# A change to a kernel

A Trainium2 kernel in raw Bass. Each change is traced through the code before it is run; then its result is given, and at the end why.

## The inputs

From the reference program:

~~~python
kernel_name = 'mk_recurrent_d1_jaxref_r8_fd75f4'
~~~

The reference program's inputs, by name, type and shape:

~~~text
L0_attn_hidden: float32 [2, 1024, 128]
L0_attn_norm1_w: float32 [128]
L0_attn_norm2_w: float32 [128]
L0_attn_g_wq: float32 [128, 128]
L0_attn_g_kv_down: float32 [128, 32]
L0_attn_g_k_up: float32 [32, 32]
L0_attn_g_v_up: float32 [32, 32]
L0_attn_g_wo: float32 [128, 128]
L0_attn_l_wq: float32 [128, 128]
L0_attn_l_wk: float32 [128, 32]
L0_attn_l_wv: float32 [128, 32]
L0_attn_l_wo: float32 [128, 128]
L0_ffn_router_weight: float32 [8, 128]
L0_ffn_router_bias: float32 [8]
L0_ffn_gate_up_proj: float32 [8, 512, 128]
L0_ffn_gate_up_proj_bias: float32 [8, 512]
L0_ffn_down_proj: float32 [8, 128, 256]
L0_ffn_down_proj_bias: float32 [8, 128]
~~~

## The kernel

This version passes the check below. Parts that the changes do not touch are left out, as marked.

~~~python
import concourse.bass as bass
from concourse import mybir
from contextlib import ExitStack
B, S, D = 2, 1024, 128
T = S // 128
H, KVH, HD = 16, 4, 8
J = H // KVH
WIN = 32
E, I = 8, 256
TOPK = 4
LIMIT, ALPHA = 7.0, 1.702
LN_EPS, RMS_EPS = 1e-5, 1e-6
HEADS = H + KVH
QK = HEADS * HD
PROJ = QK + KVH * HD
PARTS = 4
QKSCALE = 64.0
EXP_SCALE = 1.0 / (QKSCALE * QKSCALE * HD ** 0.5)
MAGIC = float(0x5F3759DF)
CH = 512
NCH = S // CH
IT = I // 128
WSCALE = 32.0
ACC = WSCALE * WSCALE
HU = NCH * E * IT
UNITS = [(b, t, kt) for b in range(B) for t in range(T) for kt in [t] + list(range(t))]
NU, NG = len(UNITS), len(UNITS) // B
ENDS = {u: UNITS[u][0] * T + UNITS[u][1] for u in range(NU) if u + 1 == NU or UNITS[u + 1][:2] != UNITS[u][:2]}
TURNS = {}
for end, tile in sorted(ENDS.items()):
    TURNS[max([end + 2] + [step + 2 for step in TURNS])] = tile
STAGES = [(b, ph) for ph in ("g", "l") for b in range(B)]
HT = T // 2
HH = HT * HEADS
LJ = 5 * T - 1
NQ, NR, NL = 11, 5, 5
NW = (4 * E + 2 * E) // 4
NGUW = E
def local_job(t, k):
    return 5 * t + k - (1 if t > 0 else 0)
def schedule():
    def spread(main, side):
        out, at = [], 0
        for i, m in enumerate(main):
            to = (i + 1) * len(side) // len(main)
            out += [m] + side[at:to]
            at = to
        return out
    def Q(qh, ks=range(NQ)):
        return [("Q", qh, k) for k in ks]
    def R(b):
        return [("R", b, k) for k in range(NR)]
    def G(lo, hi):
        return [("G", u) for u in range(lo, hi)]
    def result(b):
        return [("O", b * NCH + c) for c in range(NCH)]
    steps = []
    weights = [("W", n) for n in range(NW + 1)]
    steps += Q(0, range(3)) + spread(Q(0, range(3, NQ)), weights)
    steps += Q(1, range(2))
    steps += spread(G(-1, 9), Q(1, range(2, NQ)))
    steps += spread(G(9, NG), R(0) + Q(2) + Q(3))
    steps += spread(G(NG, NU), R(1) + Q(4) + Q(5))
    fills = []
    for n in range(B * HU + 2):
        fills += [("F", n, 0), ("F", n, 1)]
        g, r = divmod(n - 2, E * IT)
        if n >= 2 and r == E * IT - 1:
            fills += [("Y", g, 0), ("Y", g, 1)]
    local = [[("L", t, k) for k in range(NL)] for t in range(B * T + 1)]
    first = spread(sum(local[:T], []), Q(6) + Q(7))
    others = G(NU, NU + 4) + first + local[T] + result(0) + sum(local[T + 1:], [])
    steps += spread(fills, others)
    steps += result(B - 1)
    return steps
def gated_attention_moe_kernel(nc, hidden, n1, n2, g_wq, g_kvd, g_ku, g_vu, g_wo, l_wq, l_wk, l_wv, l_wo,
                               r_w, r_b, gu_w, gu_b, dn_w, dn_b, c32, c16, out):
    fp32, fp16, i32 = mybir.dt.float32, mybir.dt.float16, mybir.dt.int32
    ALU = mybir.AluOpType
    ACT = mybir.ActivationFunctionType
    AXX = mybir.AxisListType.X
    SCHEDULE = schedule()
    ctx = ExitStack()
    with ctx:
        def sb(name, shape, dt=fp32):
            return ctx.enter_context(nc.sbuf_tensor(name, shape, dt))
        def sem(name):
            return ctx.enter_context(nc.semaphore(name))
# ... lines 89 to 123 left out
        msq = sb("msq", [128, HH])
        rn = sb("rn", [128, HH])
        stk = sb("stk", [128, HH, PARTS, HD], fp16)
        qT = sb("qT", [128, B, T, J * 128], fp16)
        kz = sb("kz", [128, B, KVH, S], fp16)
        v = sb("v", [128, B, T, KVH, 32])
        P = sb("P", [128, 3, KVH * 512])
        Pp = sb("Pp", [128, 2, 512])
        oT = sb("oT", [128, 2, 512])
        on = sb("on", [128, 2, 128])
        onT = sb("onT", [128, 2, 128])
        rec = sb("rec", [128, 2, H])
        lg = sb("lg", [128, T, E])
        pair_gt = sb("pair_gt", [128, T * E * E])
        pair_eq = sb("pair_eq", [128, T * E * E])
        rank = sb("rank", [128, T * E])
        cw = sb("cw", [128, T, E])
        mx = sb("mx", [128, 2, T])
        wT = sb("wT", [E, B, S])
        wb = sb("wb", [128, E, CH])
        gate = sb("gate", [128, 2, CH])
        sig = sb("sig", [128, 2, CH])
        up = sb("up", [128, 2, CH])
        aw = sb("aw", [128, 2, CH])
        yT = sb("yT", [128, CH])
# ... lines 149 to 152 left out
        ps = ctx.enter_context(nc.psum_tensor("ps", [128, 4096], fp32))
        def bank(i, n=1):
            return ps[:, i * 512:(i + n) * 512]
        PAIR = [bank(0, 2), bank(4, 2)]
        OB = [bank(2), bank(6)]
        M = bank(3)
        SIDE = bank(7)
        LS, LO = bank(0), bank(2)
        RING = [bank(4), bank(5), bank(6)]
        Y = bank(7)
        def q_banks(qh):
            if qh == 0:
                return [bank(0), bank(1), bank(2), bank(3), bank(0), bank(1), bank(2)]
            return [SIDE if qh < 6 else bank(1)] * 7
        w_dram = nc.dram_tensor("combine_rows", [B, E, S], fp32, kind="Internal").ap()
# ... lines 168 to 192 left out
        s_qTs = sem("qT_written")
        s_lg = sem("logits_done")
        s_lgs = sem("logits_written")
        s_lx = sem("logits_shifted")
        s_le = sem("logits_exp")
        s_cw = sem("combine_done")
        s_wtp = sem("combine_transposed")
        s_wts = sem("wT_written")
        s_wst = sem("combine_stored")
# ... lines 202 to 220 left out
        s_gm = sem("gate_limited")
        s_th = sem("tanh_done")
# ... lines 223 to 235 left out
        def _(sp):
            def load_x(b, h):
                sp.dma_start(xs[:, b, h * HT:(h + 1) * HT, :],
                             hidden[b, h * HT * 128:(h + 1) * HT * 128, :].rearrange("(t p) d -> p t d", p=128)).then_inc(s_x[2 * b + h], 16)
            load_x(0, 0)
            for dst, src in ((kvd[:, :], g_kvd), (k32[:, :], c32), (kvu[:, 0:32], g_ku), (kvu[:, 32:64], g_vu),
                             (norm_w["g"][:, :], n1.rearrange("(p o) -> p o", o=1)), (wq_in["g"][:, :], g_wq),
                             (rw_in[:, :], r_w), (rb[:, :], r_b.rearrange("(o e) -> o e", o=1).to_broadcast([128, E]))):
                sp.dma_start(dst, src).then_inc(s_prep, 16)
            load_x(0, 1)
            for dst, src in ((gub_in[:, :], gu_b.rearrange("e (m j) -> (e m) j", j=128)), (dnb[:, :], dn_b),
                             (gu_in, gu_w.rearrange("e (m j) d -> j (e m) d", j=128)),
                             (dn_in, dn_w.rearrange("e d i -> d e i"))):
                sp.dma_start(dst, src).then_inc(s_ffn, 16)
            for dst, src in ((k16[:, :], c16), (norm_w["l"][:, :], n2.rearrange("(p o) -> p o", o=1)), (wo["g"][:, :], g_wo),
                             (wq_in["l"][:, :], l_wq), (wkv_in[:, 0:32], l_wk), (wkv_in[:, 32:64], l_wv), (wo["l"][:, :], l_wo)):
                sp.dma_start(dst, src).then_inc(s_att, 16)
            for b in range(1, B):
                for h in range(2):
                    load_x(b, h)
            for b in range(B):
                sp.wait_ge(s_wts, 2 * (b + 1))
                sp.dma_start(w_dram[b, :, :], wT[:, b, :]).then_inc(s_wst, 16)
            for g in range(B * NCH):
                b, c = divmod(g, NCH)
                sp.wait_ge(s_wst, 16 * (b + 1) if B == 1 else 16 * B)
                for half in range(2):
                    if g > 0:
                        sp.wait_ge(s_aw, (g - 1) * E * IT + (half + 1) * E * IT // 2)
                    es = slice(half * E // 2, (half + 1) * E // 2)
                    sp.dma_start(wb[:, es, :], w_dram[b, es, c * CH:(c + 1) * CH].rearrange("(o e) s -> o e s", o=1)
                                 .to_broadcast([128, E // 2, CH])).then_inc(s_wb[half], 16)
                done = [g - NCH, g - NCH + 1] if c == 0 and g > 0 else [g - 1, g] if g == B * NCH - 1 else []
                for r in done:
                    sp.wait_ge(s_out, r + 1)
                    rb_, rc = divmod(r, NCH)
                    sp.dma_start(out[rb_, rc * CH:(rc + 1) * CH, :].rearrange("(t p) d -> p t d", p=128),
                                 ys[:, rc * CH // 128:(rc + 1) * CH // 128, :]).then_inc(s_st, 16)
            sp.wait_ge(s_st, B * NCH * 16)
        @block.tensor
        def _(pe):
# ... lines 277 to 281 left out
            def weights(n):
# ... lines 283 to 286 left out
                if n >= NW:
                    return
                if n >= 3:
                    pe.wait_ge(s_te, n - 2)
                    if n - 3 < NGUW:
                        pe.wait_ge(s_tl, n - 2)
                for i in range(4):
                    m = 4 * n + i
                    src = gu_in[:, m, :] if m < 4 * E else dn_in[:, (m - 4 * E) // IT, ((m - 4 * E) % IT) * 128:((m - 4 * E) % IT + 1) * 128]
                    last = nc.tensor.transpose(RING[n % 3][:, i * 128:(i + 1) * 128], src, ident)
                last.then_inc(s_tp, 1)
            def qkv(qh, k):
                q, h = divmod(qh, 2)
                b, ph = STAGES[q]
                XT, PR0, PR1, LG, KT, QT0, QT1 = q_banks(qh)
                if k == 2:
                    if ph == "g":
                        pe.wait_ge(s_xn, qh + 1)
                    else:
                        pe.wait_ge(s_x1, b * T + (h + 1) * HT)
                    if qh > 0:
                        pe.wait_ge(s_qTs, 2 * qh)
                    if qh == 1:
                        pe.wait_ge(s_pe_, 6)
                    if qh in (4, 2):
                        pe.wait_ge(s_wts, qh)
                    if qh == 6:
                        pe.wait_ge(s_ex, 2 * NU)
                    for i in range(HT):
                        last = nc.tensor.transpose(XT[:, i * 128:(i + 1) * 128], x[:, b, h * HT + i, :], ident)
                    last.then_inc(s_xtp, 1)
                if k == 3 or k == 4:
                    i = k - 3
                    if k == 3:
                        pe.wait_ge(s_xts, qh + 1)
                        if qh == 0:
                            pe.wait_ge(s_pe_, 4)
                        if qh == 4:
                            pe.wait_ge(s_pe_, 7)
                    else:
                        pe.wait_ge(s_pev, 2 * qh + 1)
                    for j in range(2):
# ... lines 329 to 337 left out
                def turn(dst, t, head):
                    return nc.tensor.transpose(dst, stk[:, t * HEADS + head:t * HEADS + head + KVH, :, :].rearrange("p a b d -> p (a b d)"),
                                               k16[:, :])
                if k == 8:
# ... lines 342 to 347 left out
                if k == 9 or k == 10:
                    i = k - 9
                    if qh > 0:
                        pe.wait_ge(*((s_kTs, qh + 1) if i == 0 else (s_qTs, 2 * qh + 1)))
                    for a in range(2):
                        for j in range(J):
                            at = a * 512 + j * 128
                            last = turn((QT0, QT1)[i].bitcast(fp16)[:, at:at + 128], 2 * i + a, j * KVH)
                    last.then_inc(s_qt, 1)
            def router(b, k):
                if k >= 3:
                    i = k - 3
                    if i == 0:
                        pe.wait_ge(s_cw, b + 1)
                        pe.wait_ge(s_qTs, 4 * b + 4)
                    else:
                        pe.wait_ge(s_wts, 2 * b + 1)
                    for j in range(HT):
                        last = nc.tensor.transpose(SIDE[0:E, j * 128:(j + 1) * 128], cw[:, i * HT + j, :], ident)
                    last.then_inc(s_wtp, 1)
            def scores(u, part):
                b, t, kt = UNITS[u]
                if kt == t and t in (0, HT) and part == 0:
                    pe.wait_ge(s_kTs, 2 * b + 1 + t // HT)
                    pe.wait_ge(s_qTs, 2 * (2 * b + 1 + t // HT))
                if u == 0 and part == 1:
                    pe.wait_ge(s_te, NW)
                    pe.wait_ge(s_tl, NGUW)
                if u > 0:
                    pe.wait_ge(s_ex, 2 * u + part - 1)
                for c in (2 * part, 2 * part + 1):
                    last = nc.tensor.matmul(PAIR[part][:, (c % 2) * 512:(c % 2 + 1) * 512], kz[:, b, c, kt * 128:(kt + 1) * 128],
                                            qT[:, b, t, :], start=True, stop=True)
                last.then_inc(s_sc, 1)
# ... lines 382 to 394 left out
            def o_transpose(p):
                if p > 0:
                    pe.wait_ge(s_x1, p)
                pe.wait_ge(s_o, p + 1)
                for j in range(J):
                    last = nc.tensor.transpose(M[:, j * 128:(j + 1) * 128], oT[:, p % 2, j * 128:(j + 1) * 128], ident)
                last.then_inc(s_ot, 1)
            def on_transpose(p):
                pe.wait_ge(s_on, p + 1)
                nc.tensor.transpose(M[:, 0:128], on[:, p % 2, :], ident).then_inc(s_ont, 1)
            def project_out(p):
                pe.wait_ge(s_ons, p + 1)
                nc.tensor.matmul(M[:, 128:256], onT[:, p % 2, :], wo["g" if p < B * T else "l"][:, :], start=True, stop=True).then_inc(s_wo, 1)
            def global_step(u):
                if u - 2 in TURNS:
                    project_out(TURNS[u - 2])
                if u + 1 < NU:
                    scores(u + 1, 0)
                if u - 1 in TURNS:
                    on_transpose(TURNS[u - 1])
                if 0 <= u - 1 < NU:
                    pv(u - 1)
                if u in TURNS:
                    o_transpose(TURNS[u])
                if u + 1 < NU:
                    scores(u + 1, 1)
            def local_scores(lt, k):
                b, t = divmod(lt, T)
                n = b * LJ + local_job(t, k)
                if n == 0:
                    pe.wait_ge(s_ex, 2 * NU)
                else:
                    pe.wait_ge(s_lex, n)
                if k == 0 and t in (0, HT):
                    qh = 2 * (B + b) + t // HT
                    pe.wait_ge(s_kTs, qh + 1)
                    pe.wait_ge(s_qTs, 2 * qh + 2)
                if k < 4:
                    last = nc.tensor.matmul(LS, kz[:, b, k, t * 128:(t + 1) * 128], qT[:, b, t, :], start=True, stop=True)
# ... lines 434 to 439 left out
            def local_pv(lt):
                b, t = divmod(lt, T)
                pe.wait_ge(s_o, B * T + lt)
                pe.wait_ge(s_lmk, b * LJ + local_job(t, 4 if t else 3) + 1)
                for c in range(KVH):
                    last = nc.tensor.matmul(LO[32 * c:32 * c + 32, :], v[:, b, t, c, :], P[:, lt % 3, c * 512:(c + 1) * 512],
                                            start=True, stop=t == 0)
                if t > 0:
                    for c in range(KVH):
                        last = nc.tensor.matmul(LO[32 * c:32 * c + 32, :].rearrange("p (j q) -> p j q", q=128)[:, :, 0:WIN],
                                                v[:, b, t - 1, c, :], Pp[:, lt % 2, c * 128:(c + 1) * 128], start=False, stop=True)
                last.then_inc(s_lpv, 1)
# ... lines 452 to 464 left out
            def ffn(n, part):
                g, r = divmod(n, E * IT)
                e, i = divmod(r, IT)
                b, x0 = g // NCH, (g % NCH) * CH
                def hidden(quarter, m, done):
                    if m >= 3:
                        pe.wait_ge(s_gs if (m - 3) % 2 == 0 else s_us, (m - 3) // 2 + 1)
                    for w, src in ((guh, xh), (guh, xl), (gul, xh)):
                        last = nc.tensor.matmul(RING[m % 3], w[:, 4 * e + quarter, :], src[:, b, x0:x0 + CH],
                                                start=(w, src) == (guh, xh), stop=w is gul)
                    last.then_inc(done, 1)
                if n == 0 and part == 0:
                    pe.wait_ge(s_ex, 2 * NU)
                if n % HU == 0 and n < B * HU and part == 0:
                    pe.wait_ge(s_xl, 2 * b + 2)
                    pe.wait_ge(s_xh, 2 * b + 2)
                if n < B * HU and part == 0:
                    if n == 1:
                        pe.wait_ge(s_o, B * T)
                    hidden(i, 2 * n, s_g)
                if n < B * HU and part == 1:
                    hidden(IT + i, 2 * n + 1, s_u)
                if n >= 2 and part == 1:
                    g, r = divmod(n - 2, E * IT)
                    if r == 0 and g > 0:
                        pe.wait_ge(s_yd, g)
                    if n == 2:
                        pe.wait_ge(s_qTs, 12)
                    pe.wait_ge(s_aw, n - 1)
                    nc.tensor.matmul(Y, dnT[:, r, :], aw[:, n % 2, :], start=r == 0, stop=False).then_inc(s_dn, 1)
                    if r == E * IT - 1:
                        c = g % NCH
                        nc.tensor.matmul(Y, dnb[:, :], wT[:, g // NCH, c * CH:(c + 1) * CH], start=False, stop=True).then_inc(s_y, 1)
            def y_back(g, k):
                if k == 1:
                    pe.wait_ge(s_ys, g + 1)
                    for i in range(CH // 128):
                        last = nc.tensor.transpose(Y[:, i * 128:(i + 1) * 128], yT[:, i * 128:(i + 1) * 128], ident)
                    last.then_inc(s_yt, 1)
            steps = {"Q": qkv, "R": router, "G": global_step, "L": local_step, "F": ffn, "Y": y_back, "W": weights}
            for kind, *args in SCHEDULE:
                if kind in steps:
                    steps[kind](*args)
        @block.scalar
        def _(act):
            def weights(n):
                if n >= NW:
                    return
                act.wait_ge(s_tp, n + 1)
                if n < NGUW:
                    nc.scalar.activation(guh[:, 4 * n:4 * n + 4, :].rearrange("p a b -> p (a b)"), RING[n % 3], ACT.Copy,
                                         scale=WSCALE).then_inc(s_te, 1)
                else:
                    m = 4 * (n - NGUW)
                    nc.scalar.activation(dnT[:, m:m + 4, :].rearrange("p a b -> p (a b)"), RING[n % 3], ACT.Copy,
                                         scale=0.5).then_inc(s_te, 1)
            def qkv(qh, k):
                q, h = divmod(qh, 2)
                b, ph = STAGES[q]
                banks = q_banks(qh)
                if k == 2:
                    act.wait_ge(s_xtp, qh + 1)
                    if qh > 0:
                        act.wait_ge(s_prj, 2 * qh)
                        act.wait_ge(s_lg, min(qh, 2 * B))
                        act.wait_ge(s_xl, min(qh, 2 * B))
                    nc.scalar.activation(xT[:, :], banks[0], ACT.Copy).then_inc(s_xts, 1)
                if k == 3 and ph == "g":
                    act.wait_ge(s_xts, qh + 1)
                    nc.scalar.activation(xh[:, b, h * HT * 128:(h + 1) * HT * 128], xT[:, :], ACT.Copy, scale=WSCALE).then_inc(s_xh, 1)
                if k in (9, 10) and qh in (0, 6, 7):
                    i = k - 9
                    act.wait_ge(s_qt, 2 * qh + i + 1)
                    if qh == 6:
                        act.wait_ge(s_pv, NU)
                    t = h * HT + 2 * i
                    nc.scalar.activation(qT[:, b, t:t + 2, :].rearrange("p a b -> p (a b)"), banks[5 + i].bitcast(fp16),
                                         ACT.Copy).then_inc(s_qTs, 1)
            def router(b, k):
                if k == 1:
                    act.wait_ge(s_lx, b + 1)
                    if b > 0:
                        act.wait_ge(s_wts, 2 * b)
                    nc.scalar.activation(cw[:, :, :], lg[:, :, :], ACT.Exp).then_inc(s_le, 1)
            def global_step(u):
                if 0 <= u < NU:
                    for part in range(2):
                        act.wait_ge(s_sc, 2 * u + part + 1)
                        if part == 0 and u >= 3:
                            act.wait_ge(s_pv, u - 2)
                        nc.scalar.activation(P[:, u % 3, part * 1024:(part + 1) * 1024], PAIR[part], ACT.Exp,
                                             scale=EXP_SCALE).then_inc(s_ex, 1)
            def local_step(lt, k):
                if lt < B * T and (k < 4 or lt % T):
                    b, t = divmod(lt, T)
                    if lt == 0 and k == 0:
                        act.wait_ge(s_pv, NU)
                    if lt >= 3 and k == 0:
                        act.wait_ge(s_lpv, lt - 2)
                    act.wait_ge(s_lsc, b * LJ + local_job(t, k) + 1)
                    if k < 4:
                        nc.scalar.activation(P[:, lt % 3, k * 512:(k + 1) * 512], LS, ACT.Exp, scale=EXP_SCALE).then_inc(s_lex, 1)
                    else:
                        nc.scalar.activation(Pp[128 - WIN:128, lt % 2, :], LS[128 - WIN:128, :], ACT.Exp,
                                             scale=EXP_SCALE).then_inc(s_lex, 1)
                if lt > 0 and k == 1:
                    p = B * T + lt - 1
                    act.wait_ge(s_lpv, lt)
                    act.wait_ge(s_ot, p - 1)
                    nc.scalar.activation(oT[:, p % 2, :], LO, ACT.Copy).then_inc(s_o, 1)
            def ffn(n, part):
                if n >= B * HU:
                    return
                e, i = (n // IT) % E, n % IT
                if part == 0:
                    act.wait_ge(s_g, n + 1)
                    if n >= 2:
                        act.wait_ge(s_a, n - 1)
                    nc.scalar.activation(gate[:, n % 2, :], RING[(2 * n) % 3], ACT.Identity, scale=1.0 / ACC,
                                         bias=gub[:, e, i:i + 1]).then_inc(s_gs, 1)
                else:
                    act.wait_ge(s_gm, n + 1)
                    nc.scalar.activation(sig[:, n % 2, :], gate[:, n % 2, :], ACT.Tanh, scale=ALPHA / 2).then_inc(s_th, 1)
                    act.wait_ge(s_u, n + 1)
                    if n >= 2:
                        act.wait_ge(s_aw, n - 1)
                    nc.scalar.activation(up[:, n % 2, :], RING[(2 * n + 1) % 3], ACT.Identity, scale=1.0 / ACC,
                                         bias=gub[:, e, IT + i:IT + i + 1]).then_inc(s_us, 1)
            def y_back(g, k):
                if k == 0:
                    act.wait_ge(s_y, g + 1)
                    nc.scalar.activation(yT[:, :], Y, ACT.Copy).then_inc(s_ys, 1)
                else:
                    c = g % NCH
                    act.wait_ge(s_yt, g + 1)
                    if c == 0 and g > 0:
                        act.wait_ge(s_st, g * 16)
                    nc.scalar.activation(ys[:, c * CH // 128:(c + 1) * CH // 128, :].rearrange("p t d -> p (t d)"), Y, ACT.Tanh,
                                         scale=0.5).then_inc(s_yth, 1)
            steps = {"Q": qkv, "R": router, "G": global_step, "L": local_step, "F": ffn, "Y": y_back, "W": weights}
            for kind, *args in SCHEDULE:
                if kind in steps:
                    steps[kind](*args)
        @block.gpsimd
        def _(pool):
# ... lines 610 to 618 left out
            def qkv(qh, k):
                h, ph = qh % 2, STAGES[qh // 2][1]
                if k == 4:
                    pool.wait_ge(s_pev, 2 * qh + 2)
                    if qh > 0:
                        pool.wait_ge(s_stk, qh)
                    nc.gpsimd.tensor_tensor(sq[:, :, :], qk[:, :, :], qk[:, :, :], ALU.mult).then_inc(s_sq, 1)
                    heads = lambda a: a[:, :, :].rearrange("p (t h) d -> p t h d", t=HT)
                    cos = rope[ph][:, h * HT * HD:(h + 1) * HT * HD].rearrange("p (t o d) -> p t o d", t=HT, o=1) \
                        .to_broadcast([128, HT, HEADS, HD])
                    nc.gpsimd.tensor_tensor(heads(rot), heads(qk), cos, ALU.mult).then_inc(s_cos, 1)
            def global_step(u):
                if 0 <= u < NU and UNITS[u][1] == UNITS[u][2]:
                    for part in range(2):
                        pool.wait_ge(s_ex, 2 * u + part + 1)
                        p = P[:, u % 3, part * 1024:(part + 1) * 1024].rearrange("p (h q) -> p h q", q=128)
                        nc.gpsimd.affine_select(out=p, in_=p, compare_op=ALU.is_ge, fill=0.0, base=0,
                                                pattern=[[0, 8], [1, 128]], channel_multiplier=-1).then_inc(s_mk, 1)
            def local_step(lt, k):
                if lt < B * T and (k < 4 or lt % T):
                    b, t = divmod(lt, T)
                    pool.wait_ge(s_lex, b * LJ + local_job(t, k) + 1)
                    if k < 4:
                        p = P[:, lt % 3, k * 512:(k + 1) * 512].rearrange("p (h q) -> p h q", q=128)
                        nc.gpsimd.affine_select(out=p, in_=p, compare_op=ALU.is_ge, fill=0.0, base=0,
                                                pattern=[[0, J], [1, 128]], channel_multiplier=-1).then_inc(s_plink, 1)
                        pool.wait_ge(s_plink, 3 + 4 * lt + k)
                        nc.gpsimd.affine_select(out=p, in_=p, compare_op=ALU.is_ge, fill=0.0, base=WIN - 1,
                                                pattern=[[0, J], [-1, 128]], channel_multiplier=1).then_inc(s_lmk, 1)
                    else:
                        p = Pp[:, lt % 2, :].rearrange("p (h q) -> p h q", q=WIN)
                        nc.gpsimd.affine_select(out=p, in_=p, compare_op=ALU.is_ge, fill=0.0, base=WIN - 129,
                                                pattern=[[0, H], [-1, WIN]], channel_multiplier=1).then_inc(s_lmk, 1)
            def ffn(n, part):
                if part == 0 and 1 <= n <= B * HU:
                    m = n - 1
                    g, r = divmod(m, E * IT)
                    e = r // IT
                    if r % (E * IT // 2) == 0:
                        pool.wait_ge(s_wb[2 * r // (E * IT)], 16 * (g + 1))
                    pool.wait_ge(s_a, m + 1)
                    if m >= 2:
                        pool.wait_ge(s_dn, m - 1)
                    nc.gpsimd.tensor_tensor(aw[:, m % 2, :], up[:, m % 2, :], wb[:, e, :], ALU.mult).then_inc(s_aw, 1)
            steps = {"Q": qkv, "G": global_step, "L": local_step, "F": ffn}
            for kind, *args in SCHEDULE:
                if kind in steps:
                    steps[kind](*args)
        @block.vector
        def _(dve):
            linked = [0]
            def link(ins):
                ins.then_inc(s_link, 1)
                linked[0] += 1
                dve.wait_ge(s_link, linked[0])
            def rsqrt(y, x, n):
                t0, t1 = ntmp[:, 0, 0:n], ntmp[:, 1, 0:n]
                link(nc.vector.tensor_scalar(y.bitcast(i32), x.bitcast(i32), -0.5, MAGIC, ALU.mult, ALU.add))
                for _ in range(3):
                    link(nc.vector.scalar_tensor_tensor(t0, y, -0.5, y, ALU.mult, ALU.mult))
                    link(nc.vector.tensor_tensor(t1, t0, x, ALU.mult))
                    link(nc.vector.scalar_tensor_tensor(y, t1, 1.5, y, ALU.add, ALU.mult))
            def bcast(ap, n):
                m = ap.shape[1]
                return ap.rearrange("p (m o) -> p m o", o=1).to_broadcast([128, m, n])
            flat = lambda a: a[:, :, :].rearrange("p a d -> p (a d)")
            def projection_weights(ph):
                return nc.vector.tensor_scalar(wproj[ph][:, 0:H * HD].rearrange("p (j c d) -> p j c d", j=J, c=KVH),
                                               wq_in[ph][:, :].rearrange("p (c j d) -> p j c d", j=J, c=KVH),
                                               norm_w[ph][:, 0:1], None, ALU.mult)
            def weights(n):
                if n == 1:
                    dve.wait_ge(s_pw, 4)
                    bT = SIDE[:, 256:256 + 4 * E].rearrange("p (e m) -> p e m", m=4)
                    nc.vector.tensor_copy(gub[:, :, 0:IT], bT[:, :, 0:IT]).then_inc(s_pe_, 1)
                    nc.vector.tensor_scalar(gub[:, :, IT:2 * IT], bT[:, :, IT:2 * IT], 1.0, None, ALU.add).then_inc(s_pe_, 1)
                if 1 <= n <= NGUW:
                    m = n - 1
                    dve.wait_ge(s_te, m + 1)
                    nc.vector.scalar_tensor_tensor(gul[:, 4 * m:4 * m + 4, :].rearrange("p a b -> p (a b)"), RING[m % 3], WSCALE,
                                                   guh[:, 4 * m:4 * m + 4, :].rearrange("p a b -> p (a b)"), ALU.mult,
                                                   ALU.subtract).then_inc(s_tl, 1)
                if n == NW:
                    dve.wait_ge(s_att, 7 * 16)
# ... lines 703 to 705 left out
            def qkv(qh, k):
# ... lines 707 to 737 left out
                if k == 3 or k == 4:
# ... lines 739 to 741 left out
                    if ph == "l" and h == 0:
                        dve.wait_ge(s_pv, (b + 1) * NG)
                    dve.wait_ge(s_prj, 2 * qh + i + 1)
                    src = banks[1 + i][:, 0:2 * PROJ].rearrange("p (t n) -> p t n", t=2)
# ... lines 746 to 765 left out
                if k == 6:
                    dve.wait_ge(s_cos, qh + 1)
                    link(nc.vector.tensor_tensor(flat(rot), flat(rot), flat(rtmp), ALU.add))
                    link(nc.vector.tensor_tensor(rot[:, :, :], rot[:, :, :], bcast(rn[:, :], HD), ALU.mult))
                    if qh > 0:
                        dve.wait_ge(s_qt, 2 * qh)
                    link(nc.vector.tensor_copy(stk[:, :, 0, :], rot[:, :, :]))
                if k == 7:
                    link(nc.vector.tensor_tensor(stk[:, :, 3, :], rot[:, :, :], stk[:, :, 0, :], ALU.subtract))
                    st = stk[:, :, :, :].rearrange("p (t h) w d -> p t h w d", t=HT)
                    nc.vector.tensor_copy(st[:, :, 0:H, 1, :], st[:, :, 0:H, 0, :])
# ... lines 777 to 779 left out
                if k == 8:
                    dve.wait_ge(s_kt, qh + 1)
                    at = h * HT * 128
                    for c in range(KVH):
                        last = nc.vector.tensor_copy(kz[32 * c:32 * c + 32, b, c, at:at + HT * 128],
                                                     banks[4].bitcast(fp16)[32 * c:32 * c + 32, 0:HT * 128])
                    last.then_inc(s_kTs, 1)
                if k in (9, 10) and qh in (1, 2, 3, 4, 5):
                    i = k - 9
                    dve.wait_ge(s_qt, 2 * qh + i + 1)
                    t = h * HT + 2 * i
                    nc.vector.tensor_copy(qT[:, b, t:t + 2, :].rearrange("p a b -> p (a b)"), banks[5 + i].bitcast(fp16)).then_inc(s_qTs, 1)
                if ph == "g":
                    if k == 5:
                        dve.wait_ge(s_lg, qh + 1)
                        rbb = rb[:, :].rearrange("p (o e) -> p o e", o=1).to_broadcast([128, HT, E])
                        nc.vector.tensor_tensor(lg[:, h * HT:(h + 1) * HT, :], banks[3][:, 0:HT * E].rearrange("p (t e) -> p t e", e=E),
                                                rbb, ALU.add).then_inc(s_lgs, 1)
                    if k == (9 if qh == 0 else 4):
                        dve.wait_ge(s_xh, qh + 1)
                        at = slice(h * HT * 128, (h + 1) * HT * 128)
                        nc.vector.scalar_tensor_tensor(xl[:, b, at], xT[:, :], WSCALE, xh[:, b, at], ALU.mult, ALU.subtract).then_inc(s_xl, 1)
            def router(b, k):
                lgf = lg[:, :, :].rearrange("p t e -> p (t e)")
                gt, eq = pair_gt[:, :], pair_eq[:, :]
                if k == 0:
                    dve.wait_ge(s_lgs, 2 * b + 2)
                    mine = bcast(lgf, E).rearrange("p (t e) f -> p t e f", t=T)
                    other = lg[:, :, :].rearrange("p t (o e) -> p t o e", o=1).to_broadcast([128, T, E, E])
                    cube = lambda a: a.rearrange("p (t e f) -> p t e f", t=T, e=E)
                    nc.vector.tensor_tensor(cube(gt), other, mine, ALU.is_gt)
                    link(nc.vector.tensor_tensor(cube(eq), other, mine, ALU.is_equal))
                    link(nc.vector.tensor_reduce(mx[:, 0, :], lg[:, :, :], AXX, ALU.max))
                    nc.vector.tensor_tensor(lg[:, :, :], lg[:, :, :], bcast(mx[:, 0, :], E), ALU.subtract).then_inc(s_lx, 1)
                if k == 1:
                    before = earlier.rearrange("p (o e) -> p o e", o=1).to_broadcast([128, T, E * E])
                    rows = eq.rearrange("p (t e) -> p t e", t=T)
                    link(nc.vector.tensor_tensor(rows, rows, before, ALU.mult))
                    link(nc.vector.tensor_tensor(gt, gt, eq, ALU.add))
                    link(nc.vector.tensor_reduce(rank[:, :], gt.rearrange("p (a f) -> p a f", f=E), AXX, ALU.add))
                if k == 2:
                    dve.wait_ge(s_le, b + 1)
                    cwf = cw[:, :, :].rearrange("p t e -> p (t e)")
                    link(nc.vector.scalar_tensor_tensor(cwf, rank[:, :], TOPK - 0.5, cwf, ALU.is_lt, ALU.mult))
                    link(nc.vector.tensor_reduce(mx[:, 0, :], cw[:, :, :], AXX, ALU.add))
                    link(nc.vector.reciprocal(mx[:, 1, :], mx[:, 0, :]))
                    nc.vector.tensor_tensor(cw[:, :, :], cw[:, :, :], bcast(mx[:, 1, :], E), ALU.mult).then_inc(s_cw, 1)
                if k >= 3:
                    i = k - 3
                    dve.wait_ge(s_wtp, 2 * b + i + 1)
                    nc.vector.tensor_copy(wT[:, b, i * HT * 128:(i + 1) * HT * 128], SIDE[0:E, :]).then_inc(s_wts, 1)
            def o_normalise(p):
                dve.wait_ge(s_ot, p + 1)
                o = M.rearrange("p (j c d) -> p j c d", j=J, c=KVH)
                link(nc.vector.reciprocal(rec[:, p % 2, :].rearrange("p (j c) -> p j c", j=J), o[:, :, :, HD]))
                nc.vector.tensor_tensor(on[:, p % 2, :].rearrange("p (c j d) -> p j c d", c=KVH, j=J), o[:, :, :, 0:HD],
                                        rec[:, p % 2, :].rearrange("p (j c o) -> p j c o", j=J, o=1).to_broadcast([128, J, KVH, HD]),
                                        ALU.mult).then_inc(s_on, 1)
            def on_evacuate(p):
                dve.wait_ge(s_ont, p + 1)
                nc.vector.tensor_copy(onT[:, p % 2, :], M[:, 0:128]).then_inc(s_ons, 1)
            def residual(p):
                dve.wait_ge(s_wo, p + 1)
                xt = x[:, (p // T) % B, p % T, :]
                nc.vector.tensor_tensor(xt, M[:, 128:256], xt, ALU.add).then_inc(s_x1, 1)
            def global_step(u):
                if u - 2 in TURNS:
                    residual(TURNS[u - 2])
                if u - 1 in TURNS:
                    on_evacuate(TURNS[u - 1])
                if u in TURNS:
                    o_normalise(TURNS[u])
                if u - 1 in ENDS:
                    p = ENDS[u - 1]
                    dve.wait_ge(s_pv, u)
                    nc.vector.tensor_copy(oT[:, p % 2, :], OB[p % 2]).then_inc(s_o, 1)
            def local_step(lt, k):
                if lt > 0:
                    p = B * T + lt - 1
                    if k == 2:
                        o_normalise(p)
                    if k == 3:
                        on_evacuate(p)
                    if k == 4:
                        residual(p)
            def ffn(n, part):
                if 1 <= n <= B * HU and part == 0:
                    m = n - 1
                    dve.wait_ge(s_us, m + 1)
                    nc.vector.tensor_scalar(up[:, m % 2, :], up[:, m % 2, :], 1.0 + LIMIT, 1.0 - LIMIT, ALU.min, ALU.max)
                    dve.wait_ge(s_th, m + 1)
                    link(nc.vector.scalar_tensor_tensor(sig[:, m % 2, :], sig[:, m % 2, :], 1.0, gate[:, m % 2, :], ALU.add, ALU.mult))
                    nc.vector.tensor_tensor(up[:, m % 2, :], up[:, m % 2, :], sig[:, m % 2, :], ALU.mult).then_inc(s_a, 1)
                if n < B * HU and part == 0:
                    dve.wait_ge(s_gs, n + 1)
                    nc.vector.tensor_scalar(gate[:, n % 2, :], gate[:, n % 2, :], LIMIT, None, ALU.min).then_inc(s_gm, 1)
            def y_back(g, k):
                if k == 1:
                    c = g % NCH
                    dve.wait_ge(s_yth, g + 1)
                    y = ys[:, c * CH // 128:(c + 1) * CH // 128, :].rearrange("p t d -> p (t d)")
                    nc.vector.scalar_tensor_tensor(y, y, 1.0, Y, ALU.add, ALU.mult).then_inc(s_yd, 1)
            def result(g):
                b, c = divmod(g, NCH)
                ts = slice(c * CH // 128, (c + 1) * CH // 128)
                part = lambda a: a.rearrange("p t d -> p (t d)")
                y = part(ys[:, ts, :])
                dve.wait_ge(s_x1, (B + b) * T + (c + 1) * CH // 128)
                dve.wait_ge(s_yd, g + 1)
                link(nc.vector.scalar_tensor_tensor(y, y, 0.5, part(x[:, b, ts, :]), ALU.mult, ALU.mult))
                nc.vector.tensor_tensor(y, y, part(xs[:, b, ts, :]), ALU.add).then_inc(s_out, 1)
            dve.wait_ge(s_pw, 2)
            nc.vector.tensor_copy(kvdT[:, :], SIDE[0:32, 0:128]).then_inc(s_pe_, 1)
# ... lines 893 to 895 left out
            nc.vector.tensor_scalar(wproj["g"][:, H * HD:PROJ], SIDE[:, 128:192], norm_w["g"][:, 0:1], None, ALU.mult).then_inc(s_pe_, 1)
            steps = {"Q": qkv, "R": router, "G": global_step, "L": local_step, "F": ffn, "Y": y_back, "W": weights, "O": result}
            for kind, *args in SCHEDULE:
                if kind in steps:
                    steps[kind](*args)
_INS = ["L0_attn_hidden", "L0_attn_norm1_w", "L0_attn_norm2_w", "L0_attn_g_wq", "L0_attn_g_kv_down", "L0_attn_g_k_up",
# ... lines 902 to 904 left out
def _constants():
    import numpy as np
    f = np.float32
    parts = [np.eye(128, dtype=f), np.tile(np.tril(np.ones((E, E), f), -1).reshape(1, -1), (128, 1))]
    for base in (1000000.0, 10000.0):
        inv = (f(1.0) / f(base) ** (np.arange(0, HD, 2, dtype=f) / f(HD))).astype(f)
        ang = np.arange(S, dtype=f)[:, None] * inv[None, :]
        cos, sin = np.cos(ang), np.sin(ang)
        for a in (np.stack([cos, cos], -1), np.stack([-sin, sin], -1)):
            parts.append(a.reshape(T, 128, HD).transpose(1, 0, 2).reshape(128, T * HD).astype(f))
    return np.ascontiguousarray(np.concatenate(parts, 1)), np.eye(128, dtype=np.float16)
def kernel(**inputs):
# ... lines 917 to 923 left out
    for name, a in [(n, _np.ascontiguousarray(inputs[n])) for n in _INS] + [("const32", c32), ("const16", c16)]:
        arrays[f"in_{name}_dram"] = a
        args.append(nc.dram_tensor(f"in_{name}_dram", a.shape, _mybir.dt.from_np(a.dtype), kind="ExternalInput").ap())
    args.append(nc.dram_tensor("out_0_dram", (B, S, D), _mybir.dt.float32, kind="ExternalOutput").ap())
# ... lines 928 to 931 left out
~~~

## The check

Each version is built for the chip and then run in the instruction-level simulator with its race detector on. The run must end, and the outputs must be finite and agree with the reference within bounds. A version can fail by a data race, a semaphore race, a deadlock, NaN or inf, wrong values, a read of memory that it has not written, or a refusal by the build. The simulator fills memory that was never written with NaN and refuses most reads of bytes that still belong to an earlier tile.

## Change 1, to the kernel above

~~~diff
--- before.py
+++ after.py
@@ -58,9 +58,22 @@
     weights = [("W", n) for n in range(NW + 1)]
     steps += Q(0, range(3)) + spread(Q(0, range(3, NQ)), weights)
     steps += Q(1, range(2))
-    steps += spread(G(-1, 9), Q(1, range(2, NQ)))
-    steps += spread(G(9, NG), R(0) + Q(2) + Q(3))
-    steps += spread(G(NG, NU), R(1) + Q(4) + Q(5))
+    def side(qh, gap, after):
+        return [Q(qh, [k]) for k in range(2, 6)] + [gap[:1], Q(qh, [6, 7]) + gap[1:2], gap[2:], after][-4 if qh > 1 else -3:] \
+            + [Q(qh, [k]) for k in (8, 9, 10)]
+    between = [[] for _ in range(NU + 1)]
+    def place(at, groups):
+        for i, group in enumerate(groups):
+            between[at + i] += group
+    place(0, side(1, [], Q(2, [0, 1])))
+    place(11, side(2, R(0)[:3], Q(3, [0, 1])))
+    place(22, side(3, [], []))
+    place(33, [R(0)[3:4], R(0)[4:]] + [Q(4, [0, 1])])
+    place(NG + 2, side(4, R(1)[:3], Q(5, [0, 1])))
+    place(NG + 14, side(5, [], []))
+    place(NG + 26, [R(1)[3:4], R(1)[4:]])
+    for u in range(-1, NU):
+        steps += [("G", u)] + between[u + 1]
     fills = []
     for n in range(B * HU + 2):
         fills += [("F", n, 0), ("F", n, 1)]
@@ -253,12 +266,12 @@
             for b in range(1, B):
                 for h in range(2):
                     load_x(b, h)
-            for b in range(B):
-                sp.wait_ge(s_wts, 2 * (b + 1))
-                sp.dma_start(w_dram[b, :, :], wT[:, b, :]).then_inc(s_wst, 16)
             for g in range(B * NCH):
                 b, c = divmod(g, NCH)
-                sp.wait_ge(s_wst, 16 * (b + 1) if B == 1 else 16 * B)
+                if c == 0:
+                    sp.wait_ge(s_wts, 2 * (b + 1))
+                    sp.dma_start(w_dram[b, :, :], wT[:, b, :]).then_inc(s_wst, 16)
+                    sp.wait_ge(s_wst, 16 * (b + 1))
                 for half in range(2):
                     if g > 0:
                         sp.wait_ge(s_aw, (g - 1) * E * IT + (half + 1) * E * IT // 2)
@@ -308,8 +321,8 @@
                         pe.wait_ge(s_qTs, 2 * qh)
                     if qh == 1:
                         pe.wait_ge(s_pe_, 6)
-                    if qh in (4, 2):
-                        pe.wait_ge(s_wts, qh)
+                    if qh == 4:
+                        pe.wait_ge(s_wts, 2)
                     if qh == 6:
                         pe.wait_ge(s_ex, 2 * NU)
                     for i in range(HT):
@@ -359,7 +372,7 @@
                     i = k - 3
                     if i == 0:
                         pe.wait_ge(s_cw, b + 1)
-                        pe.wait_ge(s_qTs, 4 * b + 4)
+                        pe.wait_ge(s_qTs, 8 + 4 * b)
                     else:
                         pe.wait_ge(s_wts, 2 * b + 1)
                     for j in range(HT):
@@ -490,6 +503,7 @@
                         pe.wait_ge(s_yd, g)
                     if n == 2:
                         pe.wait_ge(s_qTs, 12)
+                        pe.wait_ge(s_wts, 4)
                     pe.wait_ge(s_aw, n - 1)
                     nc.tensor.matmul(Y, dnT[:, r, :], aw[:, n % 2, :], start=r == 0, stop=False).then_inc(s_dn, 1)
                     if r == E * IT - 1:
@@ -573,9 +587,13 @@
                     act.wait_ge(s_ot, p - 1)
                     nc.scalar.activation(oT[:, p % 2, :], LO, ACT.Copy).then_inc(s_o, 1)
             def ffn(n, part):
+                e, i = (n // IT) % E, n % IT
+                if part == 0 and 1 <= n <= B * HU:
+                    m = n - 1
+                    act.wait_ge(s_gm, m + 1)
+                    nc.scalar.activation(sig[:, m % 2, :], gate[:, m % 2, :], ACT.Tanh, scale=ALPHA / 2).then_inc(s_th, 1)
                 if n >= B * HU:
                     return
-                e, i = (n // IT) % E, n % IT
                 if part == 0:
                     act.wait_ge(s_g, n + 1)
                     if n >= 2:
@@ -583,8 +601,6 @@
                     nc.scalar.activation(gate[:, n % 2, :], RING[(2 * n) % 3], ACT.Identity, scale=1.0 / ACC,
                                          bias=gub[:, e, i:i + 1]).then_inc(s_gs, 1)
                 else:
-                    act.wait_ge(s_gm, n + 1)
-                    nc.scalar.activation(sig[:, n % 2, :], gate[:, n % 2, :], ACT.Tanh, scale=ALPHA / 2).then_inc(s_th, 1)
                     act.wait_ge(s_u, n + 1)
                     if n >= 2:
                         act.wait_ge(s_aw, n - 1)
@@ -650,7 +666,7 @@
                         nc.gpsimd.affine_select(out=p, in_=p, compare_op=ALU.is_ge, fill=0.0, base=WIN - 129,
                                                 pattern=[[0, H], [-1, WIN]], channel_multiplier=1).then_inc(s_lmk, 1)
             def ffn(n, part):
-                if part == 0 and 1 <= n <= B * HU:
+                if part == 1 and 1 <= n <= B * HU:
                     m = n - 1
                     g, r = divmod(m, E * IT)
                     e = r // IT
@@ -870,7 +886,7 @@
                     dve.wait_ge(s_th, m + 1)
                     link(nc.vector.scalar_tensor_tensor(sig[:, m % 2, :], sig[:, m % 2, :], 1.0, gate[:, m % 2, :], ALU.add, ALU.mult))
                     nc.vector.tensor_tensor(up[:, m % 2, :], up[:, m % 2, :], sig[:, m % 2, :], ALU.mult).then_inc(s_a, 1)
-                if n < B * HU and part == 0:
+                if n < B * HU and part == 1:
                     dve.wait_ge(s_gs, n + 1)
                     nc.vector.tensor_scalar(gate[:, n % 2, :], gate[:, n % 2, :], LIMIT, None, ALU.min).then_inc(s_gm, 1)
             def y_back(g, k):
~~~

### Trace

1. The hunks in order.
- `schedule()`: the three `spread` lines over G become explicit `between` lists. Router k=3,4 steps move relative to Q(2), Q(3), Q(4), Q(5).
- sync: the `w_dram` store for batch b moves into the g loop at c == 0; s_wts, s_wst.
- PE qkv: the k=2 wait `qh in (4, 2)` becomes `qh == 4`, s_wts ≥ 2.
- PE router: `s_qTs` wait 4b+4 becomes 8+4b; bank SIDE.
- PE ffn n==2: adds `s_wts ≥ 4`.
- ACT ffn: Tanh for m = n-1 moves to part 0 of step n, before the gate activation.
- Pool ffn: part 0 becomes part 1.
- DVE ffn: the gate clamp moves to part 1.

2. Schedule counts. B=2, T=8; NG = 36, NU = 72. `between` has 73 lists. For qh=1, `side(1, [], Q(2,[0,1]))` is 4 lists k=2..5, then `[gap[:1], Q(6,7)+gap[1:2], gap[2:], after][-3:]` = [Q(6,7), [], after], then 3 lists: 10 lists at 0..9. For qh=2: 4 + 4 + 3 = 11 at 11..21; gap R(0)[0], Q(6,7)+R(0)[1], R(0)[2], Q(3,[0,1]). qh=3 at 22..32. 33,34,35: R0k3, R0k4, Q(4,[0,1]). qh=4 at 38..48: gap R(1)[:3], after Q(5,[0,1]). qh=5 at 50..60. 62,63: R1 k3, k4. Highest index is 63, below 73. Every Q k=0..10 for qh 1..5 appears once, every R k once. Q(6), Q(7) remain in `first`. Order for qh=2: k=2,3,4,5, R0k0, 6,7,R0k1, R0k2, Q3 k0,1, then Q2 k=8,9,10. Thus Q(3) k 0,1 precedes Q(2) k 8..10; likewise Q(2) k0,1 precedes Q(1) k8..10.

3. What do k=0,1 do? The DVE k=0,1 body is in omitted lines 707 to 737, PE only begins printed work at k=2. The names `msq`, `rn`, and x statistics may be shared. The old schedule had Q(1, range(2)) after Q(0) completed. k=0,1 plausibly normalise x into `x[:, b, h*HT..]` and increment s_xn. k=8 writes kz from bank, k=9,10 write qT. No printed k≥8 line reads `rn` or `msq`; k=6 reads `rn`, earlier than the moved k=0,1. The omitted DVE lines cannot settle the rest.

4. G step deadlines. Scores of tile t=4 in batch 0 (HT=4): first u with t=4 is 1+2+3+4=10. PE in global_step(9) calls scores(10,0), which waits s_kTs ≥ 2 and s_qTs ≥ 4. Step G(u) is at index u+1, followed by between[u+1]. Q(1) k=8,9,10 sit at between[7], [8], [9], so after G(6), G(7), G(8). G(9) comes after; PE's own turns for k=9,10 are before scores(10,0). It closes. Batch 1: first at u=36, scores(36,0) in G(35); needs qh=2 kTs ≥3, qTs ≥6: between[21] after G(20). Fine. u=46: G(45); qh=3 at between[32] after G(31). Fine.

5. SIDE bank (bank 7) sharing. q_banks(qh) for 1..5 is SIDE for all. PE router k=3 for b=0 is at between[33], after Q(3) k=10 at 32: waits s_cw ≥1, s_qTs ≥8. After Q(3), s_qTs total = 8, all qT evacuations of SIDE up to qh=3 done. DVE writes wT at router k=3, in its stream after Q(3) k=10. After router k=4 at between[34] there is no later SIDE writer until qh=4 k=2 at between[38], with s_wts ≥2. For b=1: s_qTs ≥12 after Q(5) at 60; R1k3 at 62; good. Next SIDE use: Y in ffn n=2 waits s_qTs 12 and s_wts 4; qh ≥6 uses bank 1. Is another bank 7 user active, LO/LS? They are bank 0 and 2. So SIDE is guarded. For qh=2 k=2, the dropped s_wts wait would have been unmet then; the wait s_qTs ≥4 covers qh=1.

6. Do OB[1]=bank 6 or PAIR[1]=banks 4,5 interfere with any moved step? SIDE is only bank 7, M bank 3 belongs to o_transpose. Q(1) k=2 waits s_pe_ ≥ 6, unchanged.

7. cw and lg hazards. The cw of batch 0: written by ACT router k=1 (after s_lx), DVE k=2, read by PE k=3,4. Batch 1's lg: DVE qkv k=5 at qh=4 writes lg at between[41]; all batch 0 uses of lg: DVE k=0 (subtract), ACT Exp k=1. Does DVE wait for ACT's read of lg? DVE router k=2 waits s_le ≥1, earlier in DVE order. Good. But router R(0) k=0 is placed between Q(2) k=5 and k=6: Q(2) is batch STAGES[1]=(1,"g")! STAGES = [(0,g),(1,g),(0,l),(1,l)]; q=qh//2. So qh=0,1 → batch 0 g; qh=2,3 → batch 1 g; qh=4,5 → batch 0 l; 6,7 → batch 1 l.

8. Correcting step 7 with that. DVE qkv k=5 for qh=2 writes `lg[:, 0:HT, :]` (h=0) with s_lgs. It is at between[14] (11→k2,12→k3,13→k4,14→k5). R(0) k=0 is at between[15], after the write. Router k=0 for b=0 reads all of `lg[:, :, :]`: tiles 0..3 now hold batch 1's logits from qh=2, tiles 4..7 batch 0's. In the old schedule, `R(0) + Q(2) + Q(3)` ran the router before Q(2) k=5. Is lg indexed by batch? `lg = sb("lg", [128, T, E])`, no B dimension. Is the side list truly in this order? `[Q(qh,[k]) for k in range(2,6)] + [gap[:1], ...]`: k=5 is before gap[:1]=R(0)[0]. The DVE stream filters SCHEDULE in order, so k=5 runs before R0 k=0. No alternative copy of lg is visible: the condition `if ph == "g": if k == 5:` holds at qh=2, writing through `banks[3]`.

9. Does any printed wait stop this? DVE k=5 waits s_lg ≥3, whose producer is an unseen PE line in qkv. ACT qkv k=2 `act.wait_ge(s_lg, min(qh, 2*B))` with 2B=4 shows s_lg is incremented four times, qh 0..3. R0 k=0 waits `s_lgs ≥ 2`; it is 3 by then, passes. No deadlock. So cw for batch 0 tiles 0..3 gets batch 1's routing weights.

10. And batch 1's router: R(1) at qh=4: k=0 waits s_lgs ≥4. lg was modified by R(0) k=0: `lg - mx` in place at all tiles, so tiles 0..3 of batch 1 logits hold shifted values; qh=3 k=5 (between[25]) overwrites tiles 4..7. R(1) then reads tiles 0..3 as shifted batch 1 logits; ranks and softmax are shift invariant, so batch 1 stays nearly right. Batch 0's tokens 0..511 use the wrong combine weights.

11. Would a race be flagged instead? The lg write at qh=2 k=5 and the R(0) k=0 reads are both DVE. `nc.vector.tensor_tensor(lg...).then_inc(s_lgs)` then `dve.wait_ge(s_lgs, 2*b+2)` = 2, with the count now reaching 3 by the last write. The wait for 2 is already met by qh=0,1, so it does not order the qh=2 write (third increment) against the router's read of lg on the same engine. Is there an intervening DVE wait? At between[14] k=5 is followed by G(14): u=14 in ENDS? t ends at u=0,2,5,9,14,20,... ; TURNS: max(end+2, previous+2): 2:0, 4:1, 7:2, 11:3, 16:4, 22:5. G(14) is index 15, between[15] holds R0k0, and DVE in G(14): u-2=12, u-1=13, u=14 in none of TURNS; u-1=13 not in ENDS. So nothing from DVE runs between. The k=5 block may hold unseen instructions (lines 746-765) only before the lg block, so the lg write is the last instruction before router k=0. The `dve.wait_ge(s_lgs, 2)` does not cover it. The Trainium skill says a same-engine read-after-write on VectorE is not made safe by the DRAIN. So the router's `is_gt` reads `lg` while the third write is uncovered by any wait.

12. Would the checker treat same-engine DVE as unordered? The kernel's own `link` after each dependent op shows such waits are needed here. In the old code `dve.wait_ge(s_lgs, 2 * b + 2)` exactly served that. Here the race detector would meet it during the run, before outputs are compared. Other waits in k=5 precede the write.

13. FFN moves briefly. At part 0 of step n, ACT Tanh m=n-1 waits s_gm ≥ n, from DVE part 1 of step n-1, fed by s_gs ≥ n from ACT part 0 of n-1. DVE part 0 of n waits s_us ≥ n, s_th ≥ n: fine. Gate n waits s_a ≥ n-1. Pool part 1 of n waits s_a ≥ n; PE part 1 of n waits s_aw ≥ n-1, from step n-1. Sync: batch 0 store needs s_wts 2, batch 1 at g=2; wb overwrites guarded by s_aw. At n=16 Y steps follow steps n=17 onward; Tanh for n=32 is issued at n=32. No cycle.

14. Forecast. The faulty place is `lg`, overwritten by qh=2 k=5 before R(0) k=0 reads it. Wrong combine weights for half of batch 0 are certain, but a detector meets the unordered write and read first, because the wait for 2 does not cover the third increment. The expected first failure is a data race, with wrong values behind it.

Verdict before the run: it fails with a data race (chance of passing: 4 in 100).

### Result

The version failed with a data race.

~~~text
RaceCondition: Single-core race (core 0)
READ(lg) without proper synchronization with prior op WRITE(lg) which is DVE instruction #230, but this READ is only synchronized with DVE instructions through #229.
Prior Instruction I-4876 : DVE TensorTensor wait:S[logits_done]>=3 out=[dt.float32@lg_set:[[64, 128], [1, 32]]] in=[dt.float32@ps_set+3584:[[4096, 128], [1, 32]], dt.float32@rb_set:[[8, 128], [0, 4], [1, 8]]] op=AluOpType.add  update:S[logits_written]++1
Current Instruction I-4878 : DVE TensorTensor wait:S[logits_written]>=2 out=[dt.float32@pair_gt_set:[[512, 128], [1, 512]]] in=[dt.float32@lg_set:[[64, 128], [8, 8], [0, 8], [1, 8]], dt.float32@lg_set:[[64, 128], [1, 64], [0, 8]]] op=AluOpType.is_gt 
~~~

## Trying a fix

Steps 8 and 11 found it: DVE #230 (I-4876) is the `lg` add of Q(2) k=5, and I-4878 is the `is_gt` of R(0) k=0. Waiting for 3 would leave wrong logits even when ordered, so with one `lg` for both batches R(0)[:3] is moved ahead of that add.

~~~diff
--- before.py
+++ after.py
@@ -67,5 +67,6 @@
             between[at + i] += group
     place(0, side(1, [], Q(2, [0, 1])))
-    place(11, side(2, R(0)[:3], Q(3, [0, 1])))
+    place(10, [R(0)[:1], R(0)[1:2], R(0)[2:3]])
+    place(11, side(2, [], Q(3, [0, 1])))
     place(22, side(3, [], []))
     place(33, [R(0)[3:4], R(0)[4:]] + [Q(4, [0, 1])])
~~~

Router steps 0 to 2 now sit at 10, 11 and 12, after Q(1) k=5 and before Q(2) k=5 at 14. The DVE wait on `s_le` orders the ACT read of `lg` before its overwrite. No space is added, and `cw` is next rewritten after `s_wts` reaches 2. R(1) stays put, since Q(4) writes no logits. Left-out scratch use and a hidden later fault are the remaining risks. Chance of passing: 85 in 100.

The patched version passed the check.

By the code, router steps 0 to 2 of batch 0 now come before Q(2) k=5, and the check passes (not run on a chip). It cures the fault. It gives up the change's interleaving of these steps with Q(2) k=5 to 7. Raising the router's wait to 3 instead would order the access and keep the wrong logits.

## Why change 1 failed

A wait for at least a count orders only the writes whose increments it needs, and what is already ordered before them. In the passing kernel `R(0) + Q(2) + Q(3)` ran the router first, so the wait for 2 covered the last write, and one `lg` served both batches in turn.

A chip would be harmed (not run). By the code, batch 0 would be routed with batch 1's logits in tiles 0..3 even if the write landed in time. The Trainium skill's page on VectorE adds that the DRAIN does not make a same-engine read-after-write safe.

The trace in hindsight. The forecast was right. Steps 8, 9 and 11 decided it: one shared `lg`, qh=2 k=5 ahead of R(0) k=0, and a wait for 2 against a third increment.

Step 7 is false at "DVE qkv k=5 at qh=4 writes lg": qh=4 is phase "l", and the `lg` writers are qh 0..3. The end of step 7 corrects the batch mapping, and step 8 applies it.

Step 13 is false at "Tanh for n=32 is issued at n=32": with m = n-1, Tanh 32 is issued at n=33.

Step 3 rested on left-out lines for k=0 and k=1, as it said. The patched version keeps their early placement and the FFN moves of step 13, and it passed the check with them. It does not have the wrong combine weights of steps 9 and 10.

To carry over. When a schedule change moves one batch's producer ahead of another batch's consumer, check that each buffer between them has a separate place for each batch, or keep the consumer first. Check also that something orders the last earlier write to the bytes that the consumer reads before that read, whether the consumer's own wait or another.
